# A change to a kernel

A Trainium2 kernel in Tile for eight cores. Each change is traced through the code before it is run; then its result is given, and at the end why.

## The inputs

From the reference program:

~~~python
kernel_name = 'mk_adj_preln_d2_adj_r2_f254b9'
~~~

The reference program's inputs, by name, type and shape, before any split over the cores:

~~~text
x: bfloat16 [2048, 256]
adj: bfloat16 [2048, 2048]
L0_gnn_W1: bfloat16 [256, 64]
L0_gnn_W2: bfloat16 [64, 64]
L0_gnn_W3: bfloat16 [256, 64]
L0_gnn_U1: bfloat16 [2, 256, 256]
L0_gnn_U2: bfloat16 [2, 256, 256]
L0_gnn_U3: bfloat16 [2, 256, 256]
L0_gnn_gamma: bfloat16 [256]
L0_gnn_beta: bfloat16 [256]
L1_gnn_W_sa: bfloat16 [256, 256]
L1_gnn_a_sa: bfloat16 [1, 512]
L1_gnn_W_gcnb: bfloat16 [256, 256]
L1_gnn_b_gcnb: bfloat16 [256]
L1_gnn_Wa: bfloat16 [1, 512]
L1_gnn_ba: bfloat16 [1]
L1_gnn_Wb: bfloat16 [1, 512]
L1_gnn_bb: bfloat16 [1]
~~~

## The kernel

This version passes the check below.

~~~python
from concourse import mybir
import concourse.bass as bass
from concourse.masks import make_identity
AF = mybir.ActivationFunctionType
OP = mybir.AluOpType
ET = mybir.EngineType
BF = mybir.dt.bfloat16
F32 = mybir.dt.float32
I16 = mybir.dt.int16
GROUPS = [list(range(8))]
CODE_LO = 14209
STEPS = [1024 >> k for k in range(11)]
BIG = 30000.0
def input_shard_spec():
    return {"x": (("core_a", "core_b", "hbm"), None)}
def kernel(tc, ins, outs):
    nc = tc.nc
    pid = nc.partition_id()
    with tc.sbuf_pool(name="sb", bufs=1) as sb, tc.psum_pool(name="ps", bufs=1) as ps:
        with tc.manual_schedule(engines={ET.PE, ET.DVE, ET.Activation, ET.Pool, ET.SP}):
            body(tc, nc, ins, outs[0], pid, sb, ps)
def body(tc, nc, ins, out, pid, sb, ps):
    V, A, P, T = nc.vector, nc.scalar, nc.gpsimd, nc.tensor
    cnt = [0]
    def st(shape, dt, name, tag=None):
        cnt[0] += 1
        nm = "%s_%d" % (name, cnt[0])
        return sb.tile(shape, dt, name=nm, tag=tag or nm)
    def pt(shape, dt, name, bank):
        cnt[0] += 1
        return ps.tile(shape, dt, name="%s_%d" % (name, cnt[0]), offset=2048 * bank)
    def gather(pairs, patterns):
        ctx = tc.collective(replica_groups=GROUPS, shared_outs=[o[:] for o, _ in pairs], sems=len(pairs))
        cc = ctx.__enter__()
        left = [len(pairs)]
        sends = []
        def mk(k):
            def f():
                o, s = pairs[k]
                inc = cc.remote_dma_broadcast_einops(o[:], s, remote_sem=cc.sems[k], repeat=patterns[k])
                cc.wait_inc(cc.sems[k], inc, acquire=[o[:]])
                left[0] -= 1
                if left[0] == 0:
                    ctx.__exit__(None, None, None)
            return f
        return [mk(k) for k in range(len(pairs))]
    xo = st([128, 2, 256], BF, "xo")
    nc.sync.dma_start(out=xo[:], in_=ins["x"].rearrange("(t p) d -> p t d", p=128))
    def loadw(key, k, n, eng, idx=None, dst=None):
        t = dst if dst is not None else st([128, k // 128, n], BF, key)[:]
        s = ins[key] if idx is None else ins[key][idx]
        eng.dma_start(out=t, in_=s.rearrange("(c p) n -> p c n", p=128))
        return t
    w1 = loadw("L0_gnn_W1", 256, 64, A)
    w2 = st([64, 64], BF, "w2")
    A.dma_start(out=w2[:], in_=ins["L0_gnn_W2"][:, :])
    w3 = loadw("L0_gnn_W3", 256, 64, A)
    adjT = st([128, 16, 256], BF, "adjT")
    adjr = [st([128, 2048], BF, "adjr", tag="ta%d" % i) for i in range(2)]
    for i in range(2):
        nc.sync.dma_start(out=adjr[i][:], in_=ins["adj"][bass.ds(pid * 256 + i * 128, 128), :])
    ident = st([128, 128], BF, "ident")
    make_identity(nc, ident[:])
    mhalf = st([128, 2], F32, "mhalf")
    P.memset(mhalf[:], -0.5)
    hall = st([128, 8, 2, 258], BF, "hall")
    kall1 = st([64, 8, 256], BF, "kall1")
    hx = st([128, 2, 258], BF, "hx")
    km1 = st([64, 256], BF, "km1")
    send_h, send_k1 = gather([(hall, hx[:]), (kall1, km1[:])], ["R p t f -> S p R t f", "R p f -> S p R f"])
    V.memset(hx[:, :, 256:257], 1.0)
    V.memset(hx[:, :, 257:258], 0.0)
    ones = st([128, 128], BF, "ones")
    V.memset(ones[:], 1.0)
    eshift = st([128, 2, 256], BF, "eshift")
    V.memset(eshift[:], 0.0)
    w1T = st([64, 256], BF, "w1T")
    pp = pt([64, 256], BF, "w1Tp", 6)
    for c in range(2):
        T.transpose(pp[:, c * 128:(c + 1) * 128], w1[:, c, :], ident[:])
    A.copy(w1T[:], pp[:])
    w12 = st([128, 2, 64], BF, "w12")
    pp = pt([128, 2, 64], F32, "w12p", 7)
    for c in range(2):
        T.matmul(pp[:, c, :], w1T[:, c * 128:(c + 1) * 128], w2[:], start=True, stop=True)
    A.copy(w12[:], pp[:])
    def stats(src, name, i, mv):
        bs = st([128, 6], F32, name + "bs")
        V.bn_stats(out=bs[:], in_=src)
        V.bn_aggr(out=mv[:, i, :], in_=bs[:])
    def rstd(mv, sl, name, n, eps=1e-5):
        ve = st([128, n], F32, name + "ve")
        V.tensor_scalar(out=ve[:], in0=mv[:, sl, 1], scalar1=eps, scalar2=None, op0=OP.add)
        rs = st([128, n], F32, name + "rs")
        P.tensor_tensor(out=rs[:], in0=ve[:], in1=mhalf[:, 0:n], op=OP.pow)
        return rs
    mv0 = st([128, 2, 2], F32, "mv0")
    for i in range(2):
        stats(xo[:, i, :], "ln0", i, mv0)
    rs = rstd(mv0, slice(0, 2), "ln0", 2)
    nident = st([128, 128], BF, "nident")
    V.tensor_scalar(out=nident[:], in0=ident[:], scalar1=-1.0, scalar2=None, op0=OP.mult)
    for i in range(2):
        V.tensor_copy(eshift[:, i, i * 128:(i + 1) * 128], ident[:])
    for i in range(2):
        V.tensor_scalar(out=hx[:, i, 0:256], in0=xo[:, i, :], scalar1=mv0[:, i, 0:1], scalar2=rs[:, i:i + 1], op0=OP.subtract, op1=OP.mult)
        V.tensor_scalar(out=hx[:, i, 0:256], in0=hx[:, i, 0:256], scalar1=0.0, scalar2=None, op0=OP.max)
    send_h()
    hT = st([128, 2, 256], BF, "hT")
    pp = pt([128, 2, 256], BF, "hTp", 0)
    for i in range(2):
        isl = slice(i * 128, (i + 1) * 128)
        for c in range(2):
            T.transpose(pp[:, c, isl], hx[:, i, c * 128:(c + 1) * 128], ident[:])
        if i == 0:
            A.copy(hT[:, :, isl], pp[:, :, isl])
        else:
            V.tensor_copy(hT[:, :, isl], pp[:, :, isl])
    def qk(srcT, km, name, bk, bq):
        kp = pt([64, 256], F32, name + "kp", bk)
        for c in range(2):
            T.matmul(kp[:], w3[:, c, :], srcT[:, c, :], start=(c == 0), stop=(c == 1))
        qp = pt([64, 256], F32, name + "qp", bq)
        for c in range(2):
            T.matmul(qp[:], w12[:, c, :], srcT[:, c, :], start=(c == 0), stop=(c == 1))
        A.copy(km[:], kp[:])
        qT = st([64, 256], BF, name + "qT")
        V.tensor_copy(qT[:], qp[:])
        return qT
    qT = qk(hT, km1, "s1", 1, 2)
    send_k1()
    def hc(c, lo=0, hi=257):
        return hall[:, c // 2, c % 2, lo:hi]
    maskb = st([128, 16, 256], BF, "maskb")
    for i in range(2):
        for hf in range(2):
            pp = pt([128, 8, 128], BF, "adp", 4 + 2 * i + hf)
            for c in range(8):
                T.transpose(pp[:, c, :], adjr[i][:, (hf * 8 + c) * 128:(hf * 8 + c + 1) * 128], ident[:])
            dst = adjT[:, hf * 8:(hf + 1) * 8, i * 128:(i + 1) * 128]
            if hf == 0:
                A.copy(dst, pp[:])
            else:
                V.tensor_copy(dst, pp[:])
    for g in range(4):
        V.tensor_scalar(out=maskb[:, g * 4:(g + 1) * 4, :], in0=adjT[:, g * 4:(g + 1) * 4, :], scalar1=0.0, scalar2=BIG, op0=OP.is_equal, op1=OP.mult)
    adjc = st([128, 16, 256], BF, "adjc")
    V.memset(adjc[:, 0, 0:1], 0.0)
    S = nc.sync
    S.dma_start(out=adjc[:], in_=ins["adj"][:, bass.ds(pid * 256, 256)].rearrange("(c p) d -> p c d", p=128))
    wsa = loadw("L1_gnn_W_sa", 256, 256, S)
    acol = st([128, 2, 2], BF, "acol")
    for n in range(2):
        S.dma_start(out=acol[:, :, n:n + 1], in_=ins["L1_gnn_a_sa"][:, n * 256:(n + 1) * 256].rearrange("a (c p) -> p c a", p=128))
    u3 = st([128, 2, 512], BF, "u3")
    for s in range(2):
        loadw("L0_gnn_U3", 256, 256, S, s, u3[:, :, s * 256:(s + 1) * 256])
    u1 = [loadw("L0_gnn_U1", 256, 256, S, s) for s in range(2)]
    u2 = [loadw("L0_gnn_U2", 256, 256, S, s) for s in range(2)]
    bet = st([128, 256], BF, "bet")
    S.dma_start(out=bet[:], in_=ins["L0_gnn_beta"][:].partition_broadcast(128))
    gam = st([128, 256], BF, "gam")
    S.dma_start(out=gam[:], in_=ins["L0_gnn_gamma"][:].partition_broadcast(128))
    wgb = st([128, 2, 258], BF, "wgb")
    S.dma_start(out=wgb[:, :, 0:256], in_=ins["L1_gnn_W_gcnb"].rearrange("(c p) n -> p c n", p=128))
    wright = st([128, 2, 2], BF, "wright")
    for n, key in enumerate(["L1_gnn_Wa", "L1_gnn_Wb"]):
        S.dma_start(out=wgb[:, :, 256 + n:257 + n], in_=ins[key][:, 0:256].rearrange("a (c p) -> p c a", p=128))
        S.dma_start(out=wright[:, :, n:n + 1], in_=ins[key][:, 256:512].rearrange("a (c p) -> p c a", p=128))
    brow = st([1, 256], BF, "brow")
    S.dma_start(out=brow[:], in_=ins["L1_gnn_b_gcnb"][None, :])
    bab = st([128, 2], BF, "bab")
    S.dma_start(out=bab[:, 0:1], in_=ins["L1_gnn_ba"][:].partition_broadcast(128))
    S.dma_start(out=bab[:, 1:2], in_=ins["L1_gnn_bb"][:].partition_broadcast(128))
    tail_b = [st([128, 2048], BF, "tb") for _ in range(2)]
    tail_a = [st([128, 1024], BF, "tA") for _ in range(2)]
    jrk = [st([128, 1408], BF, "jr") for _ in range(2)]
    class Search:
        def __init__(s, qT, kall, name, NA, side, before=None):
            s.name, s.NA, s.side = name, NA, side
            s.es, s.C9, s.t, s.cd, s.R, s.acc = [None] * 2, [None] * 2, [None] * 2, [None] * 2, [None] * 2, [None] * 2
            nm = [None] * 2
            big = [None] * 2
            for i in range(2):
                big[i] = pt([128, 2048], F32, name + "big", 4 * i)
                for q in range(4):
                    T.matmul(big[i][:, q * 512:(q + 1) * 512], qT[:, i * 128:(i + 1) * 128], kall[:, 2 * q:2 * q + 2, :], start=True, stop=True)
                s.t[i] = st([128, 2], I16, name + "t")
                P.memset(s.t[i][:, 0:1], CODE_LO + STEPS[0])
                P.memset(s.t[i][:, 1:2], CODE_LO + STEPS[0] - 32768)
            for i in range(2):
                mx = st([128, 1], F32, name + "mx")
                V.reduce_max(out=mx[:], in_=big[i][:], axis=mybir.AxisListType.X)
                nm[i] = st([128, 1], F32, name + "nm")
                V.tensor_scalar(out=nm[i][:], in0=mx[:], scalar1=-1.0, scalar2=None, op0=OP.mult)
            for i in range(2):
                s.es[i] = st([128, 2048], BF, name + "e", tag="e%d" % i)
                z = st([128, 1], F32, name + "z")
                A.activation(s.es[i][:], big[i][:], AF.Exp, bias=nm[i][:], accum_out=z[:])
                s.C9[i] = st([128, 1], F32, name + "C")
                P.tensor_scalar(out=s.C9[i][:], in0=z[:], scalar1=0.9, scalar2=None, op0=OP.mult)
                if i == 0:
                    s.half(0, 0)
        def half(s, n, i, other=None):
            NA, t, e = s.NA, s.t[i], s.es[i]
            tp, tn = t[:, 0:1].bitcast(BF), t[:, 1:2].bitcast(BF)
            w = STEPS[n]
            s.R[i] = st([128, 1], F32, s.name + "R")
            A.activation(jrk[i][:, 0:NA], e[:, 0:NA], AF.Relu, bias=tn, accum_out=s.R[i][:])
            V.tensor_scalar(out=tail_b[i][:, 0:NA], in0=e[:, 0:NA], scalar1=tp, scalar2=tp, op0=OP.is_ge, op1=OP.mult)
            s.cd[i] = st([128, 2], I16, s.name + "cd")
            P.tensor_scalar(out=s.cd[i][:], in0=t[:], scalar1=(-1.0 if w == 1 else -w / 2.0), scalar2=None, op0=OP.add)
            if other is not None:
                s.fin(other, 1 - i)
            V.tensor_scalar(out=tail_a[i][:, 0:2048 - NA], in0=e[:, NA:], scalar1=tp, scalar2=None, op0=OP.max)
            V.tensor_scalar(out=tail_b[i][:, NA:], in0=e[:, NA:], scalar1=tp, scalar2=tp, op0=OP.is_lt, op1=OP.mult)
            acc = pt([128, 128], F32, s.name + "acc", 4 * i)
            s.acc[i] = acc
            nd, na = 16 - NA // 128, NA // 128
            for c in range(na):
                T.matmul(acc[:], ident[:], tail_b[i][:, c * 128:(c + 1) * 128], start=(c == 0), stop=False)
            for c in range(nd):
                T.matmul(acc[:], ident[:], tail_a[i][:, c * 128:(c + 1) * 128], start=False, stop=False)
            for c in range(na, 16):
                T.matmul(acc[:], nident[:], tail_b[i][:, c * 128:(c + 1) * 128], start=False, stop=(c == 15))
            if s.side:
                s.side.pop(0)()
        def fin(s, n, i):
            w = STEPS[n]
            F = st([128, 1], F32, s.name + "F")
            V.reduce_sum(out=F[:], in_=s.acc[i][:], axis=mybir.AxisListType.X)
            thr = st([128, 1], F32, s.name + "thr")
            P.tensor_tensor(out=thr[:], in0=s.C9[i][:], in1=s.R[i][:], op=OP.subtract)
            u = st([128, 1], F32, s.name + "u")
            P.tensor_scalar(out=u[:], in0=F[:], scalar1=thr[:], scalar2=float(w), op0=OP.is_ge, op1=OP.mult)
            tn = st([128, 2], I16, s.name + "t")
            P.tensor_scalar(out=tn[:], in0=s.cd[i][:], scalar1=u[:], scalar2=None, op0=OP.add)
            s.t[i] = tn
        def run(s):
            N = len(STEPS)
            s.half(0, 1, 0)
            for n in range(1, N):
                s.half(n, 0, n - 1)
                s.half(n, 1, n)
            s.mask(0, N - 1)
            s.mask(1)
            while s.side:
                s.side.pop(0)()
        def mask(s, i, other=None):
            am = s.am[i] = st([128, 2048], BF, s.name + "am", tag="ta%d" % i)
            for k, (lo, hi) in enumerate(PIECES[i]):
                if k == 1 and other is not None:
                    s.fin(other, 1 - i)
                sl = slice(lo, hi)
                V.tensor_scalar(out=tail_b[i][:, sl], in0=s.es[i][:, sl], scalar1=s.t[i][:, 0:1].bitcast(BF), scalar2=None, op0=OP.is_ge)
                V.tensor_tensor(out=am[:, sl], in0=tail_b[i][:, sl], in1=s.es[i][:, sl], op=OP.mult)
        am = [None, None]
        def apply(s, rhs, fill, res):
            amT = st([128, 16, 256], BF, s.name + "amT", tag="amT")
            todo = []
            fill(0)
            for i in range(2):
                acc = pt([128, 257], F32, s.name + "xap", 4 * i + 3)
                for k, (lo, hi) in enumerate(PIECES[i]):
                    n = (hi - lo) // 128
                    if lo % 1024 == 0:
                        bank = pt([128, 8, 128], BF, s.name + "tp", 4 * i + 1 + lo // 1024)
                    pp = bank[:, lo % 1024 // 128:lo % 1024 // 128 + n, :]
                    for c in range(n):
                        T.transpose(pp[:, c, :], s.am[i][:, lo + c * 128:lo + (c + 1) * 128], ident[:])
                    dst = amT[:, lo // 128:hi // 128, i * 128:(i + 1) * 128]
                    if i == 1 and k == len(PIECES[1]) - 1:
                        V.tensor_copy(dst, pp)
                    else:
                        A.copy(dst, pp)
                    while len(todo) > 1:
                        todo.pop(0)()
                    def mm(i=i, acc=acc, lo=lo, hi=hi):
                        for c in range(lo // 128, hi // 128):
                            T.matmul(acc[:], amT[:, c, i * 128:(i + 1) * 128], rhs(c), start=(c == 0), stop=(c == 15))
                        if hi == 2048:
                            res(i, acc)
                    todo.append(mm)
            while todo:
                todo.pop(0)()
    PIECES = [[(0, 1024), (1024, 2048)], [(0, 1024), (1024, 1536), (1536, 2048)]]
    y1 = st([128, 2, 256], BF, "y1")
    rc = st([128, 2, 2], F32, "rc")
    wm = st([128, 2, 512], BF, "wm")
    wall = st([128, 8, 2, 512], BF, "wall", tag="wall")
    y1T = st([128, 2, 256], BF, "y1T")
    D = {}
    def y_mm(i, g):
        def f():
            if g == 0:
                D[i] = pt([128, 257], F32, "yp", 2 + 4 * i)
            for c in range(g * 4, g * 4 + 4):
                T.matmul(D[i][:], adjT[:, c, i * 128:(i + 1) * 128], hc(c), start=(c == 0), stop=(c == 15))
        return f
    def cs_mm(i):
        def f():
            D["c", i] = pt([128, 1], F32, "csp", 3 + 4 * i)
            for c in range(16):
                T.matmul(D["c", i][:], adjc[:, c, i * 128:(i + 1) * 128], ones[:, 0:1], start=(c == 0), stop=(c == 15))
        return f
    def y_fin(i):
        def f():
            s = st([128, 2], F32, "rcs")
            V.tensor_scalar(out=s[:, 0:1], in0=D[i][:, 256:257], scalar1=1.0, scalar2=1e-12, op0=OP.add, op1=OP.max)
            V.tensor_scalar(out=s[:, 1:2], in0=D["c", i][:], scalar1=1.0, scalar2=1e-12, op0=OP.add, op1=OP.max)
            V.reciprocal(rc[:, i, :], s[:])
            V.tensor_tensor(out=y1[:, i, :], in0=D[i][:, 0:256], in1=hx[:, i, 0:256], op=OP.add)
            for k in range(2):
                V.tensor_scalar(out=wm[:, i, k * 256:(k + 1) * 256], in0=y1[:, i, :], scalar1=rc[:, i, k:k + 1], scalar2=None, op0=OP.mult)
        return f
    def w_x():
        gather([(wall, wm[:])], ["R p t f -> S p R t f"])[0]()
    def y1t(c):
        def f():
            pp = pt([128, 256], BF, "y1tp", 2 + 4 * c)
            for i in range(2):
                T.transpose(pp[:, i * 128:(i + 1) * 128], y1[:, i, c * 128:(c + 1) * 128], ident[:])
            A.copy(y1T[:, c, :], pp[:])
        return f
    vcol = st([128, 2, 1], BF, "vcol")
    vrep = st([128, 2, 128], BF, "vrep")
    wsaT = st([128, 2, 256], BF, "wsaT")
    arep = st([128, 2, 128], BF, "arep")
    vrb = st([128, 256], BF, "vrb")
    xb = st([128, 2, 256], F32, "xb")
    gh = st([128, 2], F32, "gh")
    def wsat(c):
        def f():
            pp = pt([128, 256], BF, "wsatp", 3 + 4 * c)
            for i in range(2):
                T.transpose(pp[:, i * 128:(i + 1) * 128], wsa[:, i, c * 128:(c + 1) * 128], ident[:])
            A.copy(wsaT[:, c, :], pp[:])
            P.tensor_copy(arep[:, c, :], acol[:, c, 1:2].to_broadcast([128, 128]))
        return f
    def vcalc():
        pp = pt([128, 2], F32, "vp", 3)
        for m in range(2):
            for c in range(2):
                T.matmul(pp[:, m:m + 1], wsaT[:, c, m * 128:(m + 1) * 128], acol[:, c, 0:1], start=(c == 0), stop=(c == 1))
        A.copy(vcol[:, :, 0], pp[:])
        pr = pt([128, 256], F32, "vrp", 7)
        for c in range(2):
            T.matmul(pr[:], arep[:, c, :], wsaT[:, c, :], start=(c == 0), stop=(c == 1))
        A.copy(vrb[:], pr[:])
        for m in range(2):
            P.tensor_copy(vrep[:, m, :], vcol[:, m, :].to_broadcast([128, 128]))
    def misc():
        for i in range(2):
            P.tensor_tensor(out=xb[:, i, :], in0=xo[:, i, :], in1=bet[:], op=OP.add)
        P.tensor_scalar(out=gh[:], in0=bab[:], scalar1=0.5, scalar2=None, op0=OP.mult)
    side1 = [lambda: None, lambda: None]
    for i in range(2):
        side1 += [y_mm(i, g) for g in range(4)]
    side1 += [cs_mm(0), y_fin(0), cs_mm(1), y_fin(1), w_x, y1t(0), y1t(1)]
    s1 = Search(qT, kall1, "s1", 1408, side1)
    s1.run()
    vT = st([128, 4, 256], BF, "vT")
    def v_mm(k, c0, c1, bank):
        def f():
            if c0 == 0:
                D["v", k] = pt([128, 256], F32, "vp", bank)
            pp = D["v", k]
            for c in range(c0, c1):
                T.matmul(pp[:], wall[:, c // 2, c % 2, k * 128:(k + 1) * 128], adjT[:, c, :], start=(c == 0), stop=False)
            if c1 == 16:
                for i in range(2):
                    T.matmul(pp[:], wm[:, i, k * 128:(k + 1) * 128], eshift[:, i, :], start=False, stop=(i == 1))
        return f
    def v_ev(k):
        A.copy(vT[:, k, :], D["v", k][:])
    xa1 = st([128, 2, 256], BF, "xa1")
    xaT = st([128, 2, 256], BF, "xaT")
    km2 = st([64, 256], BF, "km2")
    kall2 = st([64, 8, 256], BF, "kall2")
    gx = st([128, 2, 258], BF, "gx")
    V.memset(gx[:, :, 256:257], 1.0)
    V.memset(gx[:, :, 257:258], 0.0)
    gall = st([128, 8, 2, 258], BF, "gall")
    send_k2, send_g = gather([(kall2, km2[:]), (gall, gx[:])], ["R p f -> S p R f", "R p t f -> S p R t f"])
    def res1(i, acc):
        isl = slice(i * 128, (i + 1) * 128)
        rd = st([128, 1], F32, "rd")
        V.reciprocal(rd[:], acc[:, 256:257])
        V.tensor_scalar(out=xa1[:, i, :], in0=acc[:, 0:256], scalar1=rd[:], scalar2=None, op0=OP.mult)
        pp = pt([128, 2, 128], BF, "xaTp", 4 * i + 1)
        for c in range(2):
            T.transpose(pp[:, c, :], xa1[:, i, c * 128:(c + 1) * 128], ident[:])
        V.tensor_copy(xaT[:, :, isl], pp[:])
    s1.apply(hc, lambda k: v_mm(0, 0, 8, 0)(), res1)
    qT = qk(xaT, km2, "s2", 2, 6)
    send_k2()
    att = st([128, 2, 256], F32, "att")
    for i in range(2):
        pp = pt([128, 512], F32, "gp", 3 + 4 * i)
        for c in range(2):
            T.matmul(pp[:], xaT[:, c, i * 128:(i + 1) * 128], u3[:, c, :], start=(c == 0), stop=(c == 1))
        V.tensor_copy(gx[:, i, 0:256], pp[:, 256:512])
        A.copy(att[:, i, :], pp[:, 0:256])
    send_g()
    v_mm(0, 8, 16, 0)()
    v_ev(0)
    v_mm(1, 0, 16, 4)()
    v_ev(1)
    for f in (wsat(0), wsat(1), vcalc, misc):
        f()
    zfb = st([128, 2, 256], F32, "zfb")
    def fb(i, k):
        def f():
            pp = pt([128, 256], F32, "fbp", (3 if k == 0 else 2) + 4 * i)
            D["f", i, k] = pp
            u = (u1, u2)[k]
            for c in range(2):
                T.matmul(pp[:], y1T[:, c, i * 128:(i + 1) * 128], u[0][:, c, :], start=(c == 0), stop=False)
            for c in range(2):
                T.matmul(pp[:], vT[:, 2 * k + c, i * 128:(i + 1) * 128], u[1][:, c, :], start=False, stop=(c == 1))
        return f
    def fbs(i, k):
        def f():
            if k == 0:
                P.tensor_tensor(out=zfb[:, i, :], in0=att[:, i, :], in1=hx[:, i, 0:256], op=OP.add)
            V.scalar_tensor_tensor(out=zfb[:, i, :], in0=D["f", i, k][:], scalar=rc[:, i, k:k + 1], in1=zfb[:, i, :], op0=OP.mult, op1=OP.add)
        return f
    side2 = [lambda: None, lambda: None]
    for k in (2, 3):
        for g in range(4):
            side2.append(v_mm(k, g * 4, g * 4 + 4, 2 + 4 * (k - 2)))
        side2.append(lambda k=k: v_ev(k))
    for i in range(2):
        side2 += [fb(i, 0), fb(i, 1), fbs(i, 0), fbs(i, 1)]
    s2 = Search(qT, kall2, "s2", 1280, side2)
    s2.run()
    h2xf = [st([128, 129], F32, "h2x%d" % i) for i in range(2)]
    h2f = [st([128, 8, 129], F32, "h2all%d" % i) for i in range(2)]
    send_h2 = gather([(h2f[i], h2xf[i][:]) for i in range(2)], ["R p f -> S p R f"] * 2)
    h2all = [h2f[i][:].rearrange("p r f -> p (r f)").bitcast(BF).rearrange("p (r f) -> p r f", f=258) for i in range(2)]
    x1 = st([128, 2, 256], F32, "x1")
    yy = st([128, 2, 256], F32, "yy")
    yn = st([128, 2, 256], F32, "yn")
    mv1 = st([128, 2, 2], F32, "mv1")
    mv2 = st([128, 2, 2], F32, "mv2")
    h2T = st([128, 2, 256], BF, "h2T")
    junk = st([128, 256], BF, "junk")
    def res2(i, acc):
        sl = slice(i, i + 1)
        rd = st([128, 1], F32, "rd2")
        V.reciprocal(rd[:], acc[:, 256:257])
        V.scalar_tensor_tensor(out=yy[:, i, :], in0=acc[:, 0:256], scalar=rd[:], in1=zfb[:, i, :], op0=OP.mult, op1=OP.add)
        stats(yy[:, i, :], "ln1", i, mv1)
        rs = rstd(mv1, sl, "ln1", 1)
        V.scalar_tensor_tensor(out=yn[:, i, :], in0=yy[:, i, :], scalar=mv1[:, i, 0:1], in1=gam[:], op0=OP.subtract, op1=OP.mult)
        V.scalar_tensor_tensor(out=x1[:, i, :], in0=yn[:, i, :], scalar=rs[:], in1=xb[:, i, :], op0=OP.mult, op1=OP.add)
        stats(x1[:, i, :], "ln2", i, mv2)
        rs = rstd(mv2, sl, "ln2", 1)
        h = h2xf[i][:].bitcast(BF)
        V.tensor_scalar(out=h[:, 0:256], in0=x1[:, i, :], scalar1=mv2[:, i, 0:1], scalar2=rs[:], op0=OP.subtract, op1=OP.mult)
        V.tensor_scalar(out=h[:, 0:256], in0=h[:, 0:256], scalar1=0.0, scalar2=None, op0=OP.max)
        V.scalar_tensor_tensor(out=junk[:], in0=h[:, 0:256], scalar=1.0, in1=vrb[:], op0=OP.mult, op1=OP.mult, accum_out=h2xf[i][:, 128:129])
        send_h2[i]()
        pp = pt([128, 2, 128], BF, "h2Tp", 4 * i)
        for c in range(2):
            T.transpose(pp[:, c, :], h[:, c * 128:(c + 1) * 128], ident[:])
        A.copy(h2T[:, :, i * 128:(i + 1) * 128], pp[:])
    s2.apply(lambda c: gall[:, c // 2, c % 2, 0:257], lambda k: None, res2)
    oall = [st([128, 8, 256], BF, "oall%d" % i) for i in range(2)]
    om = [st([128, 256], BF, "om%d" % i) for i in range(2)]
    send_o = gather([(oall[i], om[i][:]) for i in range(2)], ["R p f -> S p R f"] * 2)
    slb = st([128, 256], F32, "slb")
    pp = pt([128, 256], F32, "slbp", 1)
    for c in range(2):
        T.matmul(pp[:], vrep[:, c, :], h2T[:, c, :], start=(c == 0), stop=(c == 1))
    A.copy(slb[:], pp[:])
    slp = pt([128, 2], F32, "slp", 2)
    for i in range(2):
        for c in range(2):
            T.matmul(slp[:, i:i + 1], h2T[:, c, i * 128:(i + 1) * 128], vcol[:, c, :], start=(c == 0), stop=(c == 1))
    alpha = st([128, 2], F32, "alpha")
    A.activation(alpha[:], slp[:], AF.Exp, scale=-0.01)
    xh = st([128, 2, 256], F32, "xh")
    zz = st([128, 16, 256], F32, "zz", tag="wall")
    ep = st([128, 16, 256], BF, "ep")
    nsr = [None, None]
    tp = [pt([128, 2, 128], F32, "tTp", 4 + i) for i in range(2)]
    npp = [pt([128, 2, 128], F32, "nTp", 6 + i) for i in range(2)]
    def chunk_ops(i):
        sr = h2f[i][:, :, 128]
        nsr[i] = st([128, 8], F32, "nsr")
        P.tensor_scalar(out=nsr[i][:], in0=sr, scalar1=-0.01, scalar2=None, op0=OP.mult)
        for r in range(8):
            c = 2 * r + i
            V.scalar_tensor_tensor(out=zz[:, c, :], in0=slb[:], scalar=h2f[i][:, r, 128:129], in1=maskb[:, c, :], op0=OP.add, op1=OP.max)
            A.activation(ep[:, c, :], zz[:, c, :], AF.Exp, scale=-0.99, bias=nsr[i][:, r:r + 1])
    isls = [slice(0, 128), slice(128, 256)]
    def acc_mm(dst, src, h, i):
        for r in range(8):
            c = 2 * r + h
            for k in range(2):
                T.matmul(dst[i][:, k, :], h2all[h][:, r, k * 128:(k + 1) * 128], src[:, c, isls[i]], start=(h == 0 and r == 0 and k == 0), stop=(h == 1 and r == 7 and k == 1))
    P.tensor_scalar(out=xh[:, 0, :], in0=x1[:, 0, :], scalar1=1.0, scalar2=0.5, op0=OP.mult, op1=OP.add)
    P.tensor_scalar(out=xh[:, 1, :], in0=x1[:, 1, :], scalar1=1.0, scalar2=0.5, op0=OP.mult, op1=OP.add)
    chunk_ops(0)
    for i in range(2):
        acc_mm(tp, adjT, 0, i)
    for i in range(2):
        acc_mm(npp, ep, 0, i)
    chunk_ops(1)
    tT = st([128, 2, 256], BF, "tT")
    nT = st([128, 2, 256], BF, "nT")
    gt = [None, None]
    xps = [None, None]
    for i in range(2):
        acc_mm(tp, adjT, 1, i)
        A.copy(tT[:, :, isls[i]], tp[i][:])
    for i in range(2):
        isl = isls[i]
        xp = xps[i] = pt([128, 258], F32, "xbp", 2 + i)
        for c in range(2):
            T.matmul(xp[:], tT[:, c, isl], wgb[:, c, :], start=(c == 0), stop=False)
        for c in range(2):
            T.matmul(xp[:, 256:258], h2T[:, c, isl], wright[:, c, :], start=False, stop=False)
        T.matmul(xp[:, 0:256], ones[0:1, :], brow[:], start=False, stop=True)
        gt[i] = st([128, 2], F32, "gt")
        for n in range(2):
            A.activation(gt[i][:, n:n + 1], xp[:, 256 + n:257 + n], AF.Tanh, scale=0.5, bias=gh[:, n:n + 1])
        P.tensor_scalar(out=gt[i][:], in0=gt[i][:], scalar1=0.5, scalar2=0.5, op0=OP.mult, op1=OP.add)
    t1s = []
    for i in range(2):
        t1 = st([128, 256], F32, "t1")
        V.tensor_scalar(out=t1[:], in0=xps[i][:, 0:256], scalar1=gt[i][:, 1:2], scalar2=None, op0=OP.mult)
        t1s.append(t1)
    for i in range(2):
        isl = isls[i]
        acc_mm(npp, ep, 1, i)
        ap = pt([128, 257], F32, "xap2", 0 + i)
        dp = ap[:, 256:257]
        for c in range(16):
            T.matmul(dp, ep[:, c, isl], ones[:, 0:1], start=(c == 0), stop=(c == 15))
        V.tensor_copy(nT[:, :, isl], npp[i][:])
        sc = st([128, 4], F32, "sc")
        V.tensor_scalar(out=sc[:, 0:1], in0=dp, scalar1=alpha[:, i:i + 1], scalar2=1e-5, op0=OP.mult, op1=OP.add)
        V.reciprocal(sc[:, 1:2], sc[:, 0:1])
        V.tensor_scalar(out=sc[:, 2:3], in0=sc[:, 1:2], scalar1=alpha[:, i:i + 1], scalar2=gt[i][:, 0:1], op0=OP.mult, op1=OP.mult)
        for c in range(2):
            T.matmul(ap[:, 0:256], nT[:, c, isl], wsa[:, c, :], start=(c == 0), stop=(c == 1))
        t1 = t1s[i]
        V.scalar_tensor_tensor(out=t1[:], in0=ap[:, 0:256], scalar=sc[:, 2:3], in1=t1[:], op0=OP.mult, op1=OP.add)
        A.activation(t1[:], t1[:], AF.Tanh, scale=0.5)
        V.scalar_tensor_tensor(out=om[i][:], in0=t1[:], scalar=0.5, in1=xh[:, i, :], op0=OP.mult, op1=OP.add)
        send_o[i]()
        nc.sync.dma_start(out=out.rearrange("(r t p) d -> p r t d", r=8, t=2)[:, :, i, :], in_=oall[i][:])
~~~

## The check

Each version is built for the chip and then run in the instruction-level simulator with its race detector on. The run must end, and the outputs must be finite and agree with the reference within bounds. A version can fail by a data race, a semaphore race, a deadlock, NaN or inf, wrong values, a read of memory that it has not written, or a refusal by the build. The simulator fills memory that was never written with NaN and refuses most reads of bytes that still belong to an earlier tile. Tile gives a tile its slot at its first write; tiles of one tag take their slots in the order in which the code first writes them, while other ready work may be reordered; a deadlock over slots is found when the kernel is built.

## Change 1, to the kernel above

~~~diff
--- before.py
+++ after.py
@@ -61,13 +61,11 @@
         nc.sync.dma_start(out=adjr[i][:], in_=ins["adj"][bass.ds(pid * 256 + i * 128, 128), :])
     ident = st([128, 128], BF, "ident")
     make_identity(nc, ident[:])
-    mhalf = st([128, 2], F32, "mhalf")
-    P.memset(mhalf[:], -0.5)
     hall = st([128, 8, 2, 258], BF, "hall")
     kall1 = st([64, 8, 256], BF, "kall1")
     hx = st([128, 2, 258], BF, "hx")
     km1 = st([64, 256], BF, "km1")
-    send_h, send_k1 = gather([(hall, hx[:]), (kall1, km1[:])], ["R p t f -> S p R t f", "R p f -> S p R f"])
+    send_k1, send_h = gather([(kall1, km1[:]), (hall, hx[:])], ["R p f -> S p R f", "R p t f -> S p R t f"])
     V.memset(hx[:, :, 256:257], 1.0)
     V.memset(hx[:, :, 257:258], 0.0)
     ones = st([128, 128], BF, "ones")
@@ -89,10 +87,8 @@
         V.bn_stats(out=bs[:], in_=src)
         V.bn_aggr(out=mv[:, i, :], in_=bs[:])
     def rstd(mv, sl, name, n, eps=1e-5):
-        ve = st([128, n], F32, name + "ve")
-        V.tensor_scalar(out=ve[:], in0=mv[:, sl, 1], scalar1=eps, scalar2=None, op0=OP.add)
         rs = st([128, n], F32, name + "rs")
-        P.tensor_tensor(out=rs[:], in0=ve[:], in1=mhalf[:, 0:n], op=OP.pow)
+        P.tensor_scalar(out=rs[:], in0=mv[:, sl, 1], scalar1=eps, scalar2=-0.5, op0=OP.add, op1=OP.pow)
         return rs
     mv0 = st([128, 2, 2], F32, "mv0")
     for i in range(2):
@@ -102,20 +98,36 @@
     V.tensor_scalar(out=nident[:], in0=ident[:], scalar1=-1.0, scalar2=None, op0=OP.mult)
     for i in range(2):
         V.tensor_copy(eshift[:, i, i * 128:(i + 1) * 128], ident[:])
-    for i in range(2):
-        V.tensor_scalar(out=hx[:, i, 0:256], in0=xo[:, i, :], scalar1=mv0[:, i, 0:1], scalar2=rs[:, i:i + 1], op0=OP.subtract, op1=OP.mult)
-        V.tensor_scalar(out=hx[:, i, 0:256], in0=hx[:, i, 0:256], scalar1=0.0, scalar2=None, op0=OP.max)
-    send_h()
+    xm = st([128, 2, 256], F32, "xm")
+    for i in range(2):
+        V.tensor_scalar(out=xm[:, i, :], in0=xo[:, i, :], scalar1=mv0[:, i, 0:1], scalar2=mv0[:, i, 0:1], op0=OP.max, op1=OP.subtract)
+    for i in range(2):
+        V.tensor_scalar(out=hx[:, i, 0:256], in0=xm[:, i, :], scalar1=rs[:, i:i + 1], scalar2=None, op0=OP.mult)
+    adp = {}
+    def adj_tr(i, hf, c0, c1):
+        if c0 == 0:
+            adp[i, hf] = pt([128, 8, 128], BF, "adp", 4 + 2 * i + hf)
+        pp = adp[i, hf]
+        for c in range(c0, c1):
+            T.transpose(pp[:, c, :], adjr[i][:, (hf * 8 + c) * 128:(hf * 8 + c + 1) * 128], ident[:])
+    def adj_ev(i, hf):
+        dst = adjT[:, hf * 8:(hf + 1) * 8, i * 128:(i + 1) * 128]
+        if hf == 0:
+            A.copy(dst, adp[i, hf][:])
+        else:
+            V.tensor_copy(dst, adp[i, hf][:])
+    adj_tr(0, 0, 0, 2)
     hT = st([128, 2, 256], BF, "hT")
-    pp = pt([128, 2, 256], BF, "hTp", 0)
     for i in range(2):
         isl = slice(i * 128, (i + 1) * 128)
-        for c in range(2):
-            T.transpose(pp[:, c, isl], hx[:, i, c * 128:(c + 1) * 128], ident[:])
+        pp = pt([128, 2, 128], BF, "hTp", 2 + i)
+        for c in range(2):
+            T.transpose(pp[:, c, :], hx[:, i, c * 128:(c + 1) * 128], ident[:])
         if i == 0:
-            A.copy(hT[:, :, isl], pp[:, :, isl])
+            A.copy(hT[:, :, isl], pp[:])
         else:
-            V.tensor_copy(hT[:, :, isl], pp[:, :, isl])
+            V.tensor_copy(hT[:, :, isl], pp[:])
+    adj_tr(0, 0, 2, 6)
     def qk(srcT, km, name, bk, bq):
         kp = pt([64, 256], F32, name + "kp", bk)
         for c in range(2):
@@ -127,23 +139,17 @@
         qT = st([64, 256], BF, name + "qT")
         V.tensor_copy(qT[:], qp[:])
         return qT
-    qT = qk(hT, km1, "s1", 1, 2)
+    qT = qk(hT, km1, "s1", 0, 1)
     send_k1()
+    send_h()
+    adj_tr(0, 0, 6, 8)
+    adj_ev(0, 0)
+    for i, hf in [(0, 1), (1, 0), (1, 1)]:
+        adj_tr(i, hf, 0, 8)
+        adj_ev(i, hf)
+    maskb = st([128, 16, 256], BF, "maskb")
     def hc(c, lo=0, hi=257):
         return hall[:, c // 2, c % 2, lo:hi]
-    maskb = st([128, 16, 256], BF, "maskb")
-    for i in range(2):
-        for hf in range(2):
-            pp = pt([128, 8, 128], BF, "adp", 4 + 2 * i + hf)
-            for c in range(8):
-                T.transpose(pp[:, c, :], adjr[i][:, (hf * 8 + c) * 128:(hf * 8 + c + 1) * 128], ident[:])
-            dst = adjT[:, hf * 8:(hf + 1) * 8, i * 128:(i + 1) * 128]
-            if hf == 0:
-                A.copy(dst, pp[:])
-            else:
-                V.tensor_copy(dst, pp[:])
-    for g in range(4):
-        V.tensor_scalar(out=maskb[:, g * 4:(g + 1) * 4, :], in0=adjT[:, g * 4:(g + 1) * 4, :], scalar1=0.0, scalar2=BIG, op0=OP.is_equal, op1=OP.mult)
     adjc = st([128, 16, 256], BF, "adjc")
     V.memset(adjc[:, 0, 0:1], 0.0)
     S = nc.sync
@@ -173,7 +179,7 @@
     S.dma_start(out=bab[:, 0:1], in_=ins["L1_gnn_ba"][:].partition_broadcast(128))
     S.dma_start(out=bab[:, 1:2], in_=ins["L1_gnn_bb"][:].partition_broadcast(128))
     tail_b = [st([128, 2048], BF, "tb") for _ in range(2)]
-    tail_a = [st([128, 1024], BF, "tA") for _ in range(2)]
+    tail_a = [st([128, 2048 if i == 0 else 1024], BF, "tA") for i in range(2)]
     jrk = [st([128, 1408], BF, "jr") for _ in range(2)]
     class Search:
         def __init__(s, qT, kall, name, NA, side, before=None):
@@ -185,29 +191,34 @@
                 big[i] = pt([128, 2048], F32, name + "big", 4 * i)
                 for q in range(4):
                     T.matmul(big[i][:, q * 512:(q + 1) * 512], qT[:, i * 128:(i + 1) * 128], kall[:, 2 * q:2 * q + 2, :], start=True, stop=True)
+                if i == 0 and before is not None:
+                    before()
                 s.t[i] = st([128, 2], I16, name + "t")
                 P.memset(s.t[i][:, 0:1], CODE_LO + STEPS[0])
                 P.memset(s.t[i][:, 1:2], CODE_LO + STEPS[0] - 32768)
             for i in range(2):
-                mx = st([128, 1], F32, name + "mx")
-                V.reduce_max(out=mx[:], in_=big[i][:], axis=mybir.AxisListType.X)
+                mx = st([128, 2], F32, name + "mx")
+                for h in range(2):
+                    V.reduce_max(out=mx[:, h:h + 1], in_=big[i][:, h * 1024:(h + 1) * 1024], axis=mybir.AxisListType.X)
                 nm[i] = st([128, 1], F32, name + "nm")
-                V.tensor_scalar(out=nm[i][:], in0=mx[:], scalar1=-1.0, scalar2=None, op0=OP.mult)
+                V.tensor_scalar(out=nm[i][:], in0=mx[:, 0:1], scalar1=mx[:, 1:2], scalar2=-1.0, op0=OP.max, op1=OP.mult)
             for i in range(2):
                 s.es[i] = st([128, 2048], BF, name + "e", tag="e%d" % i)
                 z = st([128, 1], F32, name + "z")
                 A.activation(s.es[i][:], big[i][:], AF.Exp, bias=nm[i][:], accum_out=z[:])
                 s.C9[i] = st([128, 1], F32, name + "C")
                 P.tensor_scalar(out=s.C9[i][:], in0=z[:], scalar1=0.9, scalar2=None, op0=OP.mult)
-                if i == 0:
-                    s.half(0, 0)
+            s.half(0, 0)
         def half(s, n, i, other=None):
-            NA, t, e = s.NA, s.t[i], s.es[i]
+            t, e = s.t[i], s.es[i]
+            NA = 0 if n == 0 and i == 0 else s.NA
             tp, tn = t[:, 0:1].bitcast(BF), t[:, 1:2].bitcast(BF)
             w = STEPS[n]
-            s.R[i] = st([128, 1], F32, s.name + "R")
-            A.activation(jrk[i][:, 0:NA], e[:, 0:NA], AF.Relu, bias=tn, accum_out=s.R[i][:])
-            V.tensor_scalar(out=tail_b[i][:, 0:NA], in0=e[:, 0:NA], scalar1=tp, scalar2=tp, op0=OP.is_ge, op1=OP.mult)
+            s.R[i] = None
+            if NA:
+                s.R[i] = st([128, 1], F32, s.name + "R")
+                A.activation(jrk[i][:, 0:NA], e[:, 0:NA], AF.Relu, bias=tn, accum_out=s.R[i][:])
+                V.tensor_scalar(out=tail_b[i][:, 0:NA], in0=e[:, 0:NA], scalar1=tp, scalar2=tp, op0=OP.is_ge, op1=OP.mult)
             s.cd[i] = st([128, 2], I16, s.name + "cd")
             P.tensor_scalar(out=s.cd[i][:], in0=t[:], scalar1=(-1.0 if w == 1 else -w / 2.0), scalar2=None, op0=OP.add)
             if other is not None:
@@ -220,7 +231,7 @@
             for c in range(na):
                 T.matmul(acc[:], ident[:], tail_b[i][:, c * 128:(c + 1) * 128], start=(c == 0), stop=False)
             for c in range(nd):
-                T.matmul(acc[:], ident[:], tail_a[i][:, c * 128:(c + 1) * 128], start=False, stop=False)
+                T.matmul(acc[:], ident[:], tail_a[i][:, c * 128:(c + 1) * 128], start=(na == 0 and c == 0), stop=False)
             for c in range(na, 16):
                 T.matmul(acc[:], nident[:], tail_b[i][:, c * 128:(c + 1) * 128], start=False, stop=(c == 15))
             if s.side:
@@ -229,8 +240,10 @@
             w = STEPS[n]
             F = st([128, 1], F32, s.name + "F")
             V.reduce_sum(out=F[:], in_=s.acc[i][:], axis=mybir.AxisListType.X)
-            thr = st([128, 1], F32, s.name + "thr")
-            P.tensor_tensor(out=thr[:], in0=s.C9[i][:], in1=s.R[i][:], op=OP.subtract)
+            thr = s.C9[i]
+            if s.R[i] is not None:
+                thr = st([128, 1], F32, s.name + "thr")
+                P.tensor_tensor(out=thr[:], in0=s.C9[i][:], in1=s.R[i][:], op=OP.subtract)
             u = st([128, 1], F32, s.name + "u")
             P.tensor_scalar(out=u[:], in0=F[:], scalar1=thr[:], scalar2=float(w), op0=OP.is_ge, op1=OP.mult)
             tn = st([128, 2], I16, s.name + "t")
@@ -248,41 +261,53 @@
                 s.side.pop(0)()
         def mask(s, i, other=None):
             am = s.am[i] = st([128, 2048], BF, s.name + "am", tag="ta%d" % i)
-            for k, (lo, hi) in enumerate(PIECES[i]):
-                if k == 1 and other is not None:
+            def ge(lo, hi):
+                V.tensor_scalar(out=tail_b[i][:, lo:hi], in0=s.es[i][:, lo:hi], scalar1=s.t[i][:, 0:1].bitcast(BF), scalar2=None, op0=OP.is_ge)
+            pieces = PIECES[i]
+            ge(*pieces[0])
+            for k, (lo, hi) in enumerate(pieces):
+                if k + 1 < len(pieces):
+                    ge(*pieces[k + 1])
+                V.tensor_tensor(out=am[:, lo:hi], in0=tail_b[i][:, lo:hi], in1=s.es[i][:, lo:hi], op=OP.mult)
+                if k == 0 and other is not None:
                     s.fin(other, 1 - i)
-                sl = slice(lo, hi)
-                V.tensor_scalar(out=tail_b[i][:, sl], in0=s.es[i][:, sl], scalar1=s.t[i][:, 0:1].bitcast(BF), scalar2=None, op0=OP.is_ge)
-                V.tensor_tensor(out=am[:, sl], in0=tail_b[i][:, sl], in1=s.es[i][:, sl], op=OP.mult)
         am = [None, None]
-        def apply(s, rhs, fill, res):
+        def apply(s, rhs, fill, post):
             amT = st([128, 16, 256], BF, s.name + "amT", tag="amT")
-            todo = []
-            fill(0)
-            for i in range(2):
-                acc = pt([128, 257], F32, s.name + "xap", 4 * i + 3)
-                for k, (lo, hi) in enumerate(PIECES[i]):
-                    n = (hi - lo) // 128
-                    if lo % 1024 == 0:
-                        bank = pt([128, 8, 128], BF, s.name + "tp", 4 * i + 1 + lo // 1024)
-                    pp = bank[:, lo % 1024 // 128:lo % 1024 // 128 + n, :]
-                    for c in range(n):
-                        T.transpose(pp[:, c, :], s.am[i][:, lo + c * 128:lo + (c + 1) * 128], ident[:])
-                    dst = amT[:, lo // 128:hi // 128, i * 128:(i + 1) * 128]
-                    if i == 1 and k == len(PIECES[1]) - 1:
-                        V.tensor_copy(dst, pp)
-                    else:
-                        A.copy(dst, pp)
-                    while len(todo) > 1:
-                        todo.pop(0)()
-                    def mm(i=i, acc=acc, lo=lo, hi=hi):
-                        for c in range(lo // 128, hi // 128):
-                            T.matmul(acc[:], amT[:, c, i * 128:(i + 1) * 128], rhs(c), start=(c == 0), stop=(c == 15))
-                        if hi == 2048:
-                            res(i, acc)
-                    todo.append(mm)
-            while todo:
-                todo.pop(0)()
+            accs = [pt([128, 257], F32, s.name + "xap", 4 * i + 3) for i in range(2)]
+            banks = {}
+            def tr(i, k):
+                lo, hi = PIECES[i][k]
+                n = (hi - lo) // 128
+                if lo % 1024 == 0:
+                    banks[i, lo // 1024] = pt([128, 8, 128], BF, s.name + "tp", 4 * i + 1 + lo // 1024)
+                pp = banks[i, lo // 1024][:, lo % 1024 // 128:lo % 1024 // 128 + n, :]
+                for c in range(n):
+                    T.transpose(pp[:, c, :], s.am[i][:, lo + c * 128:lo + (c + 1) * 128], ident[:])
+                dst = amT[:, lo // 128:hi // 128, i * 128:(i + 1) * 128]
+                if i == 1 and k > 0:
+                    V.tensor_copy(dst, pp)
+                else:
+                    A.copy(dst, pp)
+            def mm(i, k):
+                lo, hi = PIECES[i][k]
+                for c in range(lo // 128, hi // 128):
+                    T.matmul(accs[i][:], amT[:, c, i * 128:(i + 1) * 128], rhs(c), start=(c == 0), stop=(c == 15))
+            fill()
+            tr(0, 0)
+            tr(0, 1)
+            mm(0, 0)
+            tr(1, 0)
+            mm(0, 1)
+            tr(1, 1)
+            tr(1, 2)
+            post[0](0, accs[0])
+            mm(1, 0)
+            mm(1, 1)
+            mm(1, 2)
+            post[1](0, accs[0])
+            post[0](1, accs[1])
+            post[1](1, accs[1])
     PIECES = [[(0, 1024), (1024, 2048)], [(0, 1024), (1024, 1536), (1536, 2048)]]
     y1 = st([128, 2, 256], BF, "y1")
     rc = st([128, 2, 2], F32, "rc")
@@ -294,7 +319,7 @@
         def f():
             if g == 0:
                 D[i] = pt([128, 257], F32, "yp", 2 + 4 * i)
-            for c in range(g * 4, g * 4 + 4):
+            for c in range(g * 3, 16 if g == 4 else g * 3 + 3):
                 T.matmul(D[i][:], adjT[:, c, i * 128:(i + 1) * 128], hc(c), start=(c == 0), stop=(c == 15))
         return f
     def cs_mm(i):
@@ -335,7 +360,6 @@
             for i in range(2):
                 T.transpose(pp[:, i * 128:(i + 1) * 128], wsa[:, i, c * 128:(c + 1) * 128], ident[:])
             A.copy(wsaT[:, c, :], pp[:])
-            P.tensor_copy(arep[:, c, :], acol[:, c, 1:2].to_broadcast([128, 128]))
         return f
     def vcalc():
         pp = pt([128, 2], F32, "vp", 3)
@@ -348,15 +372,17 @@
             T.matmul(pr[:], arep[:, c, :], wsaT[:, c, :], start=(c == 0), stop=(c == 1))
         A.copy(vrb[:], pr[:])
         for m in range(2):
-            P.tensor_copy(vrep[:, m, :], vcol[:, m, :].to_broadcast([128, 128]))
+            V.tensor_copy(vrep[:, m, :], vcol[:, m, :].to_broadcast([128, 128]))
     def misc():
+        for c in range(2):
+            P.tensor_copy(arep[:, c, :], acol[:, c, 1:2].to_broadcast([128, 128]))
         for i in range(2):
             P.tensor_tensor(out=xb[:, i, :], in0=xo[:, i, :], in1=bet[:], op=OP.add)
         P.tensor_scalar(out=gh[:], in0=bab[:], scalar1=0.5, scalar2=None, op0=OP.mult)
     side1 = [lambda: None, lambda: None]
     for i in range(2):
-        side1 += [y_mm(i, g) for g in range(4)]
-    side1 += [cs_mm(0), y_fin(0), cs_mm(1), y_fin(1), w_x, y1t(0), y1t(1)]
+        side1 += [y_mm(i, g) for g in range(5)]
+    side1 = side1[:7] + [cs_mm(0), y_fin(0)] + side1[7:] + [cs_mm(1), y_fin(1), w_x]
     s1 = Search(qT, kall1, "s1", 1408, side1)
     s1.run()
     vT = st([128, 4, 256], BF, "vT")
@@ -382,16 +408,15 @@
     V.memset(gx[:, :, 257:258], 0.0)
     gall = st([128, 8, 2, 258], BF, "gall")
     send_k2, send_g = gather([(kall2, km2[:]), (gall, gx[:])], ["R p f -> S p R f", "R p t f -> S p R t f"])
-    def res1(i, acc):
+    def res1a(i, acc):
+        V.tensor_scalar(out=xa1[:, i, :], in0=acc[:, 0:256], scalar1=acc[:, 256:257], scalar2=None, op0=OP.divide)
+    def res1b(i, acc):
         isl = slice(i * 128, (i + 1) * 128)
-        rd = st([128, 1], F32, "rd")
-        V.reciprocal(rd[:], acc[:, 256:257])
-        V.tensor_scalar(out=xa1[:, i, :], in0=acc[:, 0:256], scalar1=rd[:], scalar2=None, op0=OP.mult)
         pp = pt([128, 2, 128], BF, "xaTp", 4 * i + 1)
         for c in range(2):
             T.transpose(pp[:, c, :], xa1[:, i, c * 128:(c + 1) * 128], ident[:])
         V.tensor_copy(xaT[:, :, isl], pp[:])
-    s1.apply(hc, lambda k: v_mm(0, 0, 8, 0)(), res1)
+    s1.apply(hc, lambda: v_mm(0, 0, 8, 0)(), (res1a, res1b))
     qT = qk(xaT, km2, "s2", 2, 6)
     send_k2()
     att = st([128, 2, 256], F32, "att")
@@ -404,10 +429,12 @@
     send_g()
     v_mm(0, 8, 16, 0)()
     v_ev(0)
-    v_mm(1, 0, 16, 4)()
-    v_ev(1)
-    for f in (wsat(0), wsat(1), vcalc, misc):
-        f()
+    for g in range(4):
+        V.tensor_scalar(out=maskb[:, g * 4:(g + 1) * 4, :], in0=adjT[:, g * 4:(g + 1) * 4, :], scalar1=0.0, scalar2=BIG, op0=OP.is_equal, op1=OP.mult)
+    misc()
+    def before2():
+        v_mm(1, 0, 16, 7)()
+        v_ev(1)
     zfb = st([128, 2, 256], F32, "zfb")
     def fb(i, k):
         def f():
@@ -430,9 +457,11 @@
         for g in range(4):
             side2.append(v_mm(k, g * 4, g * 4 + 4, 2 + 4 * (k - 2)))
         side2.append(lambda k=k: v_ev(k))
+    side2 += [y1t(0), y1t(1)]
     for i in range(2):
         side2 += [fb(i, 0), fb(i, 1), fbs(i, 0), fbs(i, 1)]
-    s2 = Search(qT, kall2, "s2", 1280, side2)
+    side2 += [wsat(0), wsat(1), vcalc]
+    s2 = Search(qT, kall2, "s2", 1408, side2, before2)
     s2.run()
     h2xf = [st([128, 129], F32, "h2x%d" % i) for i in range(2)]
     h2f = [st([128, 8, 129], F32, "h2all%d" % i) for i in range(2)]
@@ -445,7 +474,7 @@
     mv2 = st([128, 2, 2], F32, "mv2")
     h2T = st([128, 2, 256], BF, "h2T")
     junk = st([128, 256], BF, "junk")
-    def res2(i, acc):
+    def res2a(i, acc):
         sl = slice(i, i + 1)
         rd = st([128, 1], F32, "rd2")
         V.reciprocal(rd[:], acc[:, 256:257])
@@ -461,11 +490,13 @@
         V.tensor_scalar(out=h[:, 0:256], in0=h[:, 0:256], scalar1=0.0, scalar2=None, op0=OP.max)
         V.scalar_tensor_tensor(out=junk[:], in0=h[:, 0:256], scalar=1.0, in1=vrb[:], op0=OP.mult, op1=OP.mult, accum_out=h2xf[i][:, 128:129])
         send_h2[i]()
+    def res2b(i, acc):
+        h = h2xf[i][:].bitcast(BF)
         pp = pt([128, 2, 128], BF, "h2Tp", 4 * i)
         for c in range(2):
             T.transpose(pp[:, c, :], h[:, c * 128:(c + 1) * 128], ident[:])
         A.copy(h2T[:, :, i * 128:(i + 1) * 128], pp[:])
-    s2.apply(lambda c: gall[:, c // 2, c % 2, 0:257], lambda k: None, res2)
+    s2.apply(lambda c: gall[:, c // 2, c % 2, 0:257], lambda: None, (res2a, res2b))
     oall = [st([128, 8, 256], BF, "oall%d" % i) for i in range(2)]
     om = [st([128, 256], BF, "om%d" % i) for i in range(2)]
     send_o = gather([(oall[i], om[i][:]) for i in range(2)], ["R p f -> S p R f"] * 2)
~~~

### Trace

1. Hunks in order.
 - `mhalf` and its memset go; the first `gather` lists `kall1` before `hall`.
 - `rstd`: one Pool `tensor_scalar` add/pow.
 - LayerNorm+relu goes through new `xm` (2048 B). `hTp` moves from bank 0 to banks 2 and 3. `adj_tr`/`adj_ev` (banks 4-7) interleave with it.
 - `qk` takes banks 0, 1; `send_h` follows `send_k1`; `maskb` is filled later.
 - `tail_a[0]` grows to 2048 columns.
 - `Search`: `before` hook, two-part max, `half(0, 0)` after both exps with NA=0, `fin` without R, reordered `mask`, rewritten `apply` (banks 1, 2, 5, 6, accs 3, 7).
 - `y_mm` in five groups; `wsat`, `vcalc`, `misc` rearranged; side lists reordered.
 - `res1`/`res2` split; divide replaces reciprocal; `v_mm(1)` moves to bank 7; s2 NA becomes 1408.

2. Gather. `send_k1, send_h` match the pair order, and the patterns are swapped along: `kall1` gets "R p f -> S p R f", `hall` the four-dimensional one. Each `f()` uses `cc.sems[k]` with its own index. `left` goes 2, 1, 0 and the context exits on `send_h`. The sources `km1` (written in `qk`) and `hx` (columns 256, 257 memset, the rest by V) precede the sends. No wait is lost.

3. `rstd`. Does anything still read `mhalf` or `ve`? Only the removed line read them. `mv[:, 0:2, 1]` is [128,2] in SBUF, matching `rs`; for `sl` of length one it is [128,1]. Pool has SBUF operands only. (v+eps)^-0.5 is unchanged.

4. Is the new relu equal to the old one? max(x,m)-m = relu(x-m), and times rs>0 equals relu((x-m)*rs). Both pointer scalars are F32, the same dtype. `xm[:, i, :]` is written for i=0,1 before it is read.

5. Start-up banks. `w1Tp` 6 and `w12p` 7 are copied out before `adp` (1,0) and (1,1) take them. `adp[0,0]` in bank 4 receives c=0,1, then 2..5, then 6,7; `adj_ev(0,0)` follows all eight. The Skill's PSUM page says a 2-byte transpose clears the bank's bits and overwrites; nothing accumulates in bank 4, so interleaving is harmless. `hTp` is [128,2,128] in banks 2 and 3, fully written before its copy. `kp`/`qp` use 0 and 1. Then `big[0]` takes 0-3 and `big[1]` 4-7, after those readers in program order.

6. `half(0,0)`, NA=0. na=0, nd=16. `tail_a[0][:, 0:2048]` fits the widened tile and `tail_b[0][:, 0:]` is all written. The first matmul has `start=(na == 0 and c == 0)`, true only at c=0; the last is c=15 with `nident`. The sum is Σmax(e,t) - Σt[e<t] = Σe[e>=t]. With NA=1408 the old form adds R = Σrelu(e-t) and t[e>=t] over the head, the same quantity. So in `fin`, F >= C9 without R is right. The Python test `s.R[i] is not None` sees None until `fin(0,0)`, called in `half(0,1,0)`; then `half(1,0,0)` builds a real R with na=11, nd=5, and the start on `ident` c=0. At n=10, w=1 and cd adds -1, unchanged.

7. Does `acc` in bank 0 overwrite `big[0]`? Both maxima and exps are issued before `half(0,0)`, and the matmul waits for the readers of the earlier tile. `half(0,1)` writes bank 4 likewise. With s2 NA=1408, `jrk` has exactly 1408 columns, and `tail_a[1]` needs 640 of 1024.

8. The maximum: `mx[:, 0:1]` and `mx[:, 1:2]` cover 0:1024 and 1024:2048; max then times -1 gives the same bias.

9. `mask(0, 10)`: ge(0,1024), ge(1024,2048), product 0, `fin(10,1)`, product 1. `s.t[0]` was finalised in `half(10,1,10)`. `mask(1)` has three pieces: ge0, ge1, mul0, ge2, mul1, mul2; each product follows its ge. `am` takes tag ta%d after `adjr` has had its last transpose.

10. `apply`. `tr(0,0)` bank 1; `tr(0,1)` bank 2; `tr(1,0)` bank 5; `tr(1,1)` creates bank 6 at lo=1024; `tr(1,2)` has 1536%1024=512, so chunks 4..7 of that bank. The engine copy of piece 1 and the transposes of piece 2 share a tile and bank, which dependency tracking orders. `mm(0,0)` runs c 0..7 and `mm(0,1)` 8..15 before `post[0](0, ...)`. `mm(1,0..2)` covers 0..15 before `post[0](1)`. Could accs[1], created early, clash in bank 7? Its slot starts at the first write, in `mm(1,0)`, and nothing else writes bank 7 between. `xaTp` bank 1 follows the bank 1 copy; bank 5 likewise. `h2Tp` uses 0 and 4, whose search sums were read by `fin`.

11. The group open across `apply`: `v_mm(0, 0, 8, 0)` holds bank 0 until `v_mm(0, 8, 16, 0)`. Between them come banks 1, 2, 3, 5, 6, 7, then qk 2, 6 and gp 3, 7. None starts a group in bank 0.

12. `res1a` divides PSUM data by a PSUM pointer scalar. The PSUM page limits VectorE to one PSUM tensor input, and pointer scalars do not count. Divide is an ALU operation in that engine's repertoire by its Reciprocal description; whether the build accepts it in this form is the remaining doubt. The value is a/rowsum as before.

13. side1: 2 + 5 + 2 + 5 + 3 = 17 entries against 22 halves. Groups g=0..4 cover c 0-2, 3-5, 6-8, 9-11, 12-15, once each. `yp` 2, `csp` 3, then 6, 7; `acc` is in 0, 4. `y_fin(0)` reads both its sums. `w_x` comes after both `wm` rows.

14. `before2` sits between `big[0]` (0-3) and `big[1]` (4-7). Bank 7 held `gp`, read by V and A; then `v_mm(1,...)`, then `v_ev(1)`, then `big[1]`. vT[1] is written before `fb(i,0)`, which reads vT 0 and 1.

15. side2: 2 + 10 + 2 + 8 + 3 = 25; 22 pop in halves and 3 in the closing while. `y1t` banks 2, 6 come after `v_ev(2)` and `v_ev(3)`, and before `fb`. `wsat` and `vcalc` use 3, 7 after `fbs(1,0)`. `arep` is written in `misc`, called before s2, thus before `vcalc`; `vrb`, `vrep`, `vcol` are ready before `res2a` and the slb matmul. `maskb` is filled from `adjT` before `chunk_ops`. `wall` has its last read in `v_mm(3)`, before `zz`.

16. Space. Large tiles add up to about 189,800 B per partition including `xm` and the `tail_a` growth. About 264 search scalars at 32 B add 8,448, other small ones about 2,000: near 200,300 against about 212,800. It fits.

17. Cycles: each engine's added work depends only on earlier lines, so program order gives a valid completion order. `before` waits on nothing later.

18. Weighing: no hunk leaves an unwritten read, a lost group or a crossed bank. The riskiest new access is the full-width `tail_a[0]` first step with `start` moved, closed by `start=(na == 0 and c == 0)` and the 2048-wide tile. The residual doubt is operand legality of the divide. The forecast is a pass.

Verdict before the run: it passes the check (chance of passing: 85 in 100).

### Result

The version was refused by the build.

~~~text
AssertionError: tensor_scalar on nc.gpsimd: op0=add and op1=pow must each be one of bypass, add, subtract, mult, max, min, is_equal, is_gt, is_ge, is_le, is_lt, the Pool engine's TENSOR_SCALAR op set (neuron-cc: NCC_IXCG966 "Instruction engine check failed (Pool)"; a bit-vector op pair is a Vector-engine-only form there, NCC_IBIR766). not_equal and the bit-vector ops run on nc.vector.tensor_scalar; divide, pow, mod and abs_max on neither engine's tensor_scalar
~~~

## Trying a fix

The message refuses a `tensor_scalar` on `nc.gpsimd` with op0=add and op1=pow: pow is outside the Pool TENSOR_SCALAR op set. The changed line in `rstd`, `P.tensor_scalar(out=rs[:], ..., scalar2=-0.5, op0=OP.add, op1=OP.pow)`, sets it off at its first call, for `ln0`. Step 3 checked spaces and shapes, not that op set. The message also says that neither engine's `tensor_scalar` takes divide or pow, so moving `rstd` to Vector would not help. The same slip stands in `res1a`, whose `OP.divide` the build has not reached yet; step 12 left that as its doubt. A repair needs pow as Pool `tensor_tensor`, the form that passed, with `mhalf` as exponent and eps added first, and a reciprocal followed by a multiply in `res1a`.

~~~diff
--- before.py
+++ after.py
@@ -62,4 +62,6 @@
     ident = st([128, 128], BF, "ident")
     make_identity(nc, ident[:])
+    mhalf = st([128, 2], F32, "mhalf")
+    P.memset(mhalf[:], -0.5)
     hall = st([128, 8, 2, 258], BF, "hall")
     kall1 = st([64, 8, 256], BF, "kall1")
@@ -89,5 +91,7 @@
     def rstd(mv, sl, name, n, eps=1e-5):
         rs = st([128, n], F32, name + "rs")
-        P.tensor_scalar(out=rs[:], in0=mv[:, sl, 1], scalar1=eps, scalar2=-0.5, op0=OP.add, op1=OP.pow)
+        ve = st([128, n], F32, name + "ve")
+        V.tensor_scalar(out=ve[:], in0=mv[:, sl, 1], scalar1=eps, scalar2=None, op0=OP.add)
+        P.tensor_tensor(out=rs[:], in0=ve[:], in1=mhalf[:, 0:n], op=OP.pow)
         return rs
     mv0 = st([128, 2, 2], F32, "mv0")
@@ -410,5 +414,7 @@
     send_k2, send_g = gather([(kall2, km2[:]), (gall, gx[:])], ["R p f -> S p R f", "R p t f -> S p R t f"])
     def res1a(i, acc):
-        V.tensor_scalar(out=xa1[:, i, :], in0=acc[:, 0:256], scalar1=acc[:, 256:257], scalar2=None, op0=OP.divide)
+        rd = st([128, 1], F32, "rd")
+        V.reciprocal(rd[:], acc[:, 256:257])
+        V.tensor_scalar(out=xa1[:, i, :], in0=acc[:, 0:256], scalar1=rd[:], scalar2=None, op0=OP.mult)
     def res1b(i, acc):
         isl = slice(i * 128, (i + 1) * 128)
~~~

Both replacements use forms that the passing kernel built, and no pow or divide is left in a `tensor_scalar`. The new tiles are `mhalf`, five `ve` and two `rd`: eight slots of 32 bytes, 256 bytes beside roughly 200,300 of about 212,800. Banks and group order stay as the change set them. What remains is a second fault that the early refusal hid, in the reordered gather, the first search step or the moved side work; the recount of banks and side lists finds none. Chance of passing: 86 in 100.

The patched version passed the check.

The run confirms the patched version as a whole in the simulator, though not on a chip; neither replacement was tested alone. The patch removes the refused pow and the divide that the message also rules out, and gives up the fused `rstd` and the direct divide, while the rest of change 1 stays. "A repair needs pow as Pool `tensor_tensor`" is too strong: a ScalarE `Sqrt` followed by a VectorE reciprocal would be another route, not tried here.

## Why change 1 failed

What decides the case is the set of operations that one instruction accepts on one engine; the rule is the build message's own. The passing kernel was protected because it took the power by `tensor_tensor` and the division by `V.reciprocal` plus a multiply, leaving only accepted operations to `tensor_scalar`. The build stops at the first illegal form, so the one in `res1a` was never reported.

On a chip. The build refuses this version, so no program exists and nothing reaches a chip.

The trace in hindsight. Step 3 went wrong: its "Pool has SBUF operands only" and "(v+eps)^-0.5 is unchanged" do not ask whether the instruction accepts pow. The printed code held a warning. The passing `rstd` spent a memset tile and a separate instruction to call pow through `tensor_tensor`, and every other Pool `tensor_scalar` uses only add, mult or is_ge.

Step 12 did raise the legality of the divide, then leaned on the engine's Reciprocal description. That shows that the datapath can divide, not that `tensor_scalar` accepts the operation. The patched version has neither form.

Step 18 then ranked the widened `tail_a[0]` access as the riskiest and overlooked pow. The counts of 17 and 25 side entries in steps 13 and 15 hold.

To carry over. When a change puts an operation into a `tensor_scalar`, alone or by fusing two instructions, check each op against the set that instruction accepts on that engine; pow accepted in a Pool `tensor_tensor`, or a reciprocal on VectorE, does not license pow or divide there.
